# A change to a kernel

A Trainium2 kernel in raw Bass. Each change is traced through the code before it is run; then its result is given, and at the end why.

## The inputs

From the reference program:

~~~python
kernel_name = 'mk_dlrm_tower_d1_rec_r8_e3bb91'
~~~

The reference program's inputs, by name, type and shape:

~~~text
r_bottom_output: float32 [2048, 128]
ids: int32 [2048, 26]
tbl_0: float32 [125000, 128]
tbl_1: float32 [12500, 128]
tbl_2: float32 [12500, 128]
tbl_3: float32 [1000, 128]
tbl_4: float32 [1000, 128]
tbl_5: float32 [12500, 128]
tbl_6: float32 [1250, 128]
tbl_7: float32 [12500, 128]
tbl_8: float32 [12500, 128]
tbl_9: float32 [1000, 128]
tbl_10: float32 [1250, 128]
tbl_11: float32 [12500, 128]
tbl_12: float32 [12500, 128]
tbl_13: float32 [1000, 128]
tbl_14: float32 [1000, 128]
tbl_15: float32 [12500, 128]
tbl_16: float32 [1250, 128]
tbl_17: float32 [1000, 128]
tbl_18: float32 [1250, 128]
tbl_19: float32 [12500, 128]
tbl_20: float32 [1000, 128]
tbl_21: float32 [1000, 128]
tbl_22: float32 [1000, 128]
tbl_23: float32 [1000, 128]
tbl_24: float32 [1000, 128]
tbl_25: float32 [1000, 128]
W_top1: float32 [479, 512]
b_top1: float32 [512]
W_top2: float32 [512, 256]
b_top2: float32 [256]
W_top3: float32 [256, 1]
~~~

## The kernel

This version passes the check below.

~~~python
from contextlib import ExitStack
import concourse.bass as bass
from concourse import mybir
P = 128
D = 128
BATCH = 2048
TABLES = 26
SLOTS = TABLES + 1
BLOCK_TILES = 4
TILES = BATCH // P
BLOCKS = TILES // BLOCK_TILES
BLOCK = P * BLOCK_TILES
HIDDEN1, HIDDEN2 = 512, 256
M1, M2 = HIDDEN1 // P, HIDDEN2 // P
ONEHOT = [3, 4, 9, 13, 14, 17, 20, 21, 22, 23, 24]
LOOKUPS = (9, 10, 10, 9)
ALWAYS = min(LOOKUPS)
ONEHOT_ROWS = 1000
CHUNKS = 8
ACT_CHUNK = 5
DVE_PARTS = CHUNKS - 1
ROW_PARTS = ONEHOT_ROWS // CHUNKS
EVEN_PARTS = ROW_PARTS // 16 * 16
GATHERED = [f for f in range(TABLES) if f not in ONEHOT] + ONEHOT[:ALWAYS - 1:-1]
NG = TABLES - ALWAYS
SLOT_TABLES = GATHERED + ONEHOT[:ALWAYS]
SLOT_OF = [1 + SLOT_TABLES.index(f) for f in ONEHOT]
GROUP = 4
ROWS_RING = 2
FIRST_TILES = 2
HIGH_RING = 2
LOW_RING = 4
WANTED_RING = 3
PACK = 4
GRAM = SLOTS - 1
RUN = P // PACK
WIDE = PACK * GRAM
BANK = 512
BANK_GROUPS = 4
CHUNK_GROUPS = 2 * BANK_GROUPS
TILE_CHUNKS = RUN // CHUNK_GROUPS
FEATURE_RING = 5
PRODUCTS_RING = 2
LAST_ROW = (PACK - 1) * SLOTS + GRAM
PARTS = [(b, 0, BLOCK_TILES) for b in range(BLOCKS - 1)] + [(BLOCKS - 1, 0, 2), (BLOCKS - 1, 2, BLOCK_TILES)]
PAIR_TILES = 3
TRIPLES = [(24, 26), (21, 24), (18, 20), (15, 18), (12, 14), (9, 11), (6, 8), (3, 5), (1, 2)]
assert sum(n for _, n in TRIPLES) == P and all(n >= g + 2 for g, n in TRIPLES[:-1])
FIRST_ROW = [sum(n for _, n in TRIPLES[:i]) for i in range(len(TRIPLES))]
K1 = PAIR_TILES + 1
F32 = mybir.dt.float32
F32R = mybir.dt.float32r
I32 = mybir.dt.int32
ALU = mybir.AluOpType
ACT = mybir.ActivationFunctionType
def groups_of(t):
    n = TABLES - LOOKUPS[t // BLOCK_TILES]
    return [min(GROUP, n - g) for g in range(0, n, GROUP)]
LENGTH = {"lookup": 41, "gram": 16, "layer1": 27, "layer2": 52, "output": 10, "turn": 5}
GATHER_LENGTH = 13
GATHER_START = 60
def products_and_lookups():
    def gram(t):
        return [("gram", t, j) for j in range(TILE_CHUNKS)]
    def with_layers(t, part):
        g = gram(t)
        l = [("layer1", part, m) for m in range(M1)]
        return [g[0], l[0], g[1], *l[1:], g[2], ("layer2", part, 0), g[3], ("output", part, 0)]
    def spread(some, others):
        steps, taken = [], 0
        for i, step in enumerate(some):
            steps.append(step)
            upto = (i + 1) * len(others) // len(some)
            steps += others[taken:upto]
            taken = upto
        return steps
    def lookups(b):
        return [("lookup", b, i) for i in range(LOOKUPS[b])]
    steps = lookups(0)
    for b in range(BLOCKS - 1):
        t = b * BLOCK_TILES
        steps += gram(t)
        steps += with_layers(t + 1, b - 1) if b else gram(t + 1)
        some = lookups(b + 1)
        steps += gram(t + 2) + some[:2] + spread(some[2:-3], gram(t + 3)) + some[-3:]
    t, last = TILES - BLOCK_TILES, len(PARTS) - 1
    steps += gram(t) + with_layers(t + 1, last - 2) + gram(t + 2)
    for part in (last - 1, last):
        steps += [("layer1", part, m) for m in range(M1)] + [("layer2", part, 0), ("output", part, 0)]
        steps += gram(t + 3) if part < last else []
    return steps
def order():
    turns = [("turn", t, g) for t in range(TILES) for g in range(len(groups_of(t)))]
    steps, now, gathered = [], 0, GATHER_START
    grams = 0
    def turn():
        nonlocal now, gathered
        step = turns.pop(0)
        gathered += groups_of(step[1])[step[2]] * GATHER_LENGTH
        now = max(now, gathered) + LENGTH["turn"]
        steps.append(step)
    def rows_are_there():
        t, g = turns[0][1:]
        return t < grams // TILE_CHUNKS + FEATURE_RING and gathered + groups_of(t)[g] * GATHER_LENGTH <= now
    for step in products_and_lookups():
        if turns and rows_are_there():
            turn()
        while step[0] == "gram" and turns and turns[0][1] <= step[1]:
            turn()
        steps.append(step)
        now += LENGTH[step[0]]
        grams += step[0] == "gram"
    return steps
ORDER = order()
LOOKUP_STEPS = [step for step in ORDER if step[0] == "lookup"]
def accumulations():
    number = {}
    for kind, b, i in ORDER:
        if kind in ("lookup", "layer1", "output"):
            number[kind, b, i] = len(number)
        if kind == "layer2":
            for m in range(M2):
                number[kind, b, m] = len(number)
    return number
FILL = accumulations()
PAIRS_AFTER = {("lookup", b + 1, LOOKUPS[b + 1] - 2): b for b in range(BLOCKS - 1)}
PAIRS_AFTER["gram", TILES - 2, 1] = len(PARTS) - 2
def lookup_number(b, i):
    return sum(LOOKUPS[:b]) + i
def follows_layers(n):
    at = ORDER.index(LOOKUP_STEPS[n])
    before = ORDER.index(LOOKUP_STEPS[n - 1])
    return any(kind == "layer2" for kind, _, _ in ORDER[before:at])
def lookup_after_layers(b):
    at = ORDER.index(("layer2", b, 0))
    later = [n for n, step in enumerate(LOOKUP_STEPS) if ORDER.index(step) > at]
    return later[0] if later else None
def dlrm_tower(nc, xT, ids, onehot_ids, row_numbers, gathered, onehot_tables, w1, b1, w2, b2, w3, square, out):
    with ExitStack() as ctx:
        def sb(name, shape, dt=F32):
            return ctx.enter_context(nc.sbuf_tensor(name, shape, dt))
        def sb_as(raw_name, name, shape):
            with nc.sbuf_tensor(raw_name, shape, F32) as raw:
                pass
            return raw, sb(name, shape, F32R)
        def psum(name, shape):
            return ctx.enter_context(nc.psum_tensor(name, shape, F32))
        def sem(name):
            return ctx.enter_context(nc.semaphore(name))
        identity = sb("identity", [P, P])
        index = sb("index", [P, TILES, NG], I32)
        rows = sb("rows", [P, ROWS_RING, NG, D])
        features = sb("features", [P, FEATURE_RING, P // 2, SLOTS, 2])
        bottom = sb("bottom", [P, BLOCK])
        bottom_hi = sb("bottom_hi", [P, BLOCK], F32R)
        bottom_lo = sb("bottom_lo", [P, BLOCK], F32R)
        row_number = sb("row_number", [P, CHUNKS + 2])
        distance = sb("distance", [P, BLOCK])
        table_hi = sb("table_hi", [P, HIGH_RING, CHUNKS, D], F32R)
        table_raw, table_lo = sb_as("table_raw", "table_lo", [P, LOW_RING, CHUNKS, D])
        wanted = sb("wanted", [P, WANTED_RING, BLOCK], I32)
        products = sb("products", [P, PRODUCTS_RING, PACK, GRAM, RUN])
        pairs_hi = sb("pairs_hi", [P, BLOCK_TILES, PACK, PAIR_TILES, RUN], F32R)
        pairs, pairs_lo = sb_as("pairs", "pairs_lo", [P, BLOCK_TILES, PACK, PAIR_TILES, RUN])
        w1_hi = sb("w1_hi", [P, K1, HIDDEN1], F32R)
        w1_raw, w1_lo = sb_as("w1_raw", "w1_lo", [P, K1, HIDDEN1])
        w2_hi = sb("w2_hi", [P, M1, HIDDEN2], F32R)
        w2_raw, w2_lo = sb_as("w2_raw", "w2_lo", [P, M1, HIDDEN2])
        b1_sb = sb("b1_sb", [P, M1])
        b2_sb = sb("b2_sb", [P, M2])
        w3_sb = sb("w3_sb", [P, M2])
        h1_and, onehot = sb_as("h1", "onehot", [P, CHUNKS, BLOCK])
        h1 = h1_and[:, M1:2 * M1]
        h1_hi = onehot[:, 0:M1]
        h1_lo = onehot[:, M1:2 * M1]
        h2 = [pairs[:, :, :, 1 + m, :] for m in range(M2)]
        y_sb = sb("y_sb", [1, BLOCK])
        turned = psum("turned", [P, 2, GROUP, P])
        gram = psum("gram", [P, 2, 2, BANK])
        acc = psum("acc", [P, 2, BLOCK])
        index_landed = [sem(f"index_landed{h}") for h in range(2)]
        rows_landed = [[sem(f"rows_landed{r}_{g}") for g in range(-(-NG // GROUP))] for r in range(ROWS_RING)]
        bottom_landed = sem("bottom_landed")
        raw_landed = [sem(f"raw_landed{r}") for r in range(LOW_RING)]
        wanted_landed = [sem(f"wanted_landed{r}") for r in range(WANTED_RING)]
        w1_landed = sem("w1_landed")
        w2_landed = sem("w2_landed")
        small_landed = sem("small_landed")
        row_number_landed = sem("row_number_landed")
        square_landed = [sem(f"square_landed{r}") for r in range(PRODUCTS_RING)]
        pairs_landed = sem("pairs_landed")
        out_landed = sem("out_landed")
        identity_zero = sem("identity_zero")
        identity_ready = sem("identity_ready")
        transposed = sem("transposed")
        grammed = sem("grammed")
        onehot_used = sem("onehot_used")
        accumulated = sem("accumulated")
        turned_out = sem("turned_out")
        act_products = sem("act_products")
        acc_out = sem("acc_out")
        table_high = sem("table_high")
        distance_ready = sem("distance_ready")
        act_chunk_ready = sem("act_chunk_ready")
        weights_high = sem("weights_high")
        dve_products = sem("dve_products")
        table_split = sem("table_split")
        onehot_ready = sem("onehot_ready")
        weights_split = sem("weights_split")
        slot0_ready = sem("slot0_ready")
        bottom_high = sem("bottom_high")
        bottom_split = sem("bottom_split")
        pairs_high = sem("pairs_high")
        pairs_split = sem("pairs_split")
        h1_high = sem("h1_high")
        h1_split = sem("h1_split")
        ACT_CHUNKS = (1, 3)
        DVE_CHUNKS = tuple(j for j in range(TILE_CHUNKS) if j not in ACT_CHUNKS)
        def landings(ring, n):
            return 16 * (n // ring + 1)
        def groups_before(t):
            return sum(len(groups_of(s)) for s in range(t))
        def rows_count(t, g):
            return 16 * sum(groups_of(s)[g] for s in range(t % ROWS_RING, t + 1, ROWS_RING) if g < len(groups_of(s)))
        def chunks_taken(chunks, n):
            return sum(j % TILE_CHUNKS in chunks for j in range(n))
        def pieces(b):
            at = b * BLOCK_TILES % FEATURE_RING
            n = min(BLOCK_TILES, FEATURE_RING - at)
            return [(at, 0, n)] + ([(0, n, BLOCK_TILES - n)] if n < BLOCK_TILES else [])
        def slot_of(at, tiles, slot):
            return features[:, at:at + tiles, :, slot, :]
        def tiles(part, of):
            return of[:, PARTS[part][1]:PARTS[part][2]]
        def samples(part, of):
            return of[:, PARTS[part][1] * P:PARTS[part][2] * P]
        def width(part):
            return P * (PARTS[part][2] - PARTS[part][1])
        def at_least(eng, semaphore, count):
            if count > 0:
                eng.wait_ge(semaphore, count)
        def load_table(eng, n, i):
            of = onehot_tables[i].rearrange("(p c) d -> p c d", c=CHUNKS)
            for at in (slice(0, EVEN_PARTS), slice(EVEN_PARTS, ROW_PARTS)):
                eng.dma_start(table_raw[at, n % LOW_RING], of[at]).then_inc(raw_landed[n % LOW_RING], 16)
        def store_place(eng, t, s):
            b, q = divmod(t, BLOCK_TILES)
            eng.dma_start(square[b % 2, q, s],
                          products[SLOTS * s:SLOTS * s + GRAM, t % PRODUCTS_RING, s].rearrange("f g t -> f (g t)")
                          ).then_inc(square_landed[t % PRODUCTS_RING], 16)
        def load_triple(eng, part, i):
            (g, n), row, (b, first, end) = TRIPLES[i], FIRST_ROW[i], PARTS[part]
            eng.dma_start(pairs[row:row + n, first:end].rearrange("f q s k t -> f (q s) (k t)"),
                          square[b % 2, first:end, :, 0:n, (g - 1) * RUN:(g - 1 + PAIR_TILES) * RUN].rearrange(
                              "q s f n -> f (q s) n")).then_inc(pairs_landed, 16)
        block = ctx.enter_context(nc.Block())
        @block.sync
        def _(sp):
            def load_raw(n):
                b, i = LOOKUP_STEPS[n][1:]
                if n >= LOW_RING:
                    sp.wait_ge(accumulated, FILL[LOOKUP_STEPS[n - LOW_RING]] + 1)
                load_table(sp, n, i)
            def load_wanted(n):
                b, i = LOOKUP_STEPS[n][1:]
                if n >= WANTED_RING:
                    sp.wait_ge(onehot_ready, (n - WANTED_RING + 1) * DVE_PARTS)
                    sp.wait_ge(act_chunk_ready, n - WANTED_RING + 1)
                sp.dma_start(wanted[:, n % WANTED_RING, :],
                             onehot_ids[i:i + 1, b * BLOCK:(b + 1) * BLOCK].to_broadcast([P, BLOCK])
                             ).then_inc(wanted_landed[n % WANTED_RING], 16)
            def load_bottom(b):
                at_least(sp, bottom_split, b)
                sp.dma_start(bottom[:], xT[:, b * BLOCK:(b + 1) * BLOCK]).then_inc(bottom_landed, 16)
            def load_index(part):
                tiles = slice(0, FIRST_TILES) if part == 0 else slice(FIRST_TILES, TILES)
                sp.dma_start(index[:, tiles], ids[:, tiles]).then_inc(index_landed[part], 16)
            def store_products(t):
                sp.wait_ge(act_products, chunks_taken(ACT_CHUNKS, (t + 1) * TILE_CHUNKS))
                sp.wait_ge(dve_products, chunks_taken(DVE_CHUNKS, (t + 1) * TILE_CHUNKS))
                for s in range(PACK):
                    store_place(sp, t, s)
            def load_pairs(part):
                b, first, end = PARTS[part]
                for t in range(b * BLOCK_TILES + end - PRODUCTS_RING, b * BLOCK_TILES + end):
                    sp.wait_ge(square_landed[t % PRODUCTS_RING], (t // PRODUCTS_RING + 1) * PACK * 16)
                if part:
                    sp.wait_ge(acc_out, FILL["output", part - 1, 0] + 1)
                for i in range(len(TRIPLES)):
                    load_triple(sp, part, i)
            load_index(0)
            load_wanted(0)
            sp.dma_start(row_number[:], row_numbers).then_inc(row_number_landed, 16)
            load_raw(1)
            load_wanted(1)
            load_raw(2)
            load_index(1)
            load_wanted(2)
            load_raw(3)
            for kind, x, y in ORDER:
                if kind == "lookup":
                    n = lookup_number(x, y)
                    if n + WANTED_RING < len(LOOKUP_STEPS):
                        load_wanted(n + WANTED_RING)
                    if n + LOW_RING < len(LOOKUP_STEPS):
                        load_raw(n + LOW_RING)
                    if (x, y) == (0, 3):
                        load_bottom(0)
                if kind == "gram":
                    b, q = divmod(x, BLOCK_TILES)
                    if (x, y) == (0, 0):
                        sp.dma_start(w1_raw[:], w1).then_inc(w1_landed, 16)
                        sp.dma_start(w2_raw[:], w2).then_inc(w2_landed, 16)
                        for to, of in ((b1_sb, b1), (b2_sb, b2), (w3_sb, w3)):
                            sp.dma_start(to[:], of).then_inc(small_landed, 16)
                    if b < BLOCKS - 1 and (q, y) == (2, 0):
                        load_bottom(b + 1)
                    if y == TILE_CHUNKS - 1:
                        store_products(x)
                if (kind, x, y) in PAIRS_AFTER:
                    load_pairs(PAIRS_AFTER[kind, x, y])
                if (kind, x, y) == ("gram", TILES - 1, TILE_CHUNKS - 1):
                    load_pairs(len(PARTS) - 1)
            sp.wait_ge(out_landed, 16 * len(PARTS))
        @block.gpsimd
        def _(pool):
            pool.memset(identity[:], 0.0).then_inc(identity_zero, 1)
            pool.wait_ge(identity_zero, 1)
            pool.affine_select(out=identity[:], in_=identity[:], compare_op=ALU.not_equal, fill=1.0,
                               base=0, pattern=[[-1, P]], channel_multiplier=1).then_inc(identity_ready, 1)
            for t in range(TILES):
                if t in (0, FIRST_TILES):
                    pool.wait_ge(index_landed[0 if t == 0 else 1], 16)
                for g, size in enumerate(groups_of(t)):
                    if t >= ROWS_RING:
                        before = t - ROWS_RING
                        if g == 0:
                            pool.wait_ge(transposed, groups_before(before) + 2)
                        if g == 2:
                            pool.wait_ge(transposed, groups_before(before + 1))
                    for f in range(GROUP * g, GROUP * g + size):
                        pool.indirect_dma_start(
                            out=rows[:, t % ROWS_RING, f, :], out_offset=None, in_=gathered[f],
                            in_offset=bass.IndirectOffsetOnAxis(ap=index[:, t, f:f + 1], axis=0),
                        ).then_inc(rows_landed[t % ROWS_RING][g], 16)
        @block.tensor
        def _(pe):
            def lookup(b, i):
                n, fill = lookup_number(b, i), FILL["lookup", b, i]
                at_least(pe, acc_out, fill - 1)
                pe.wait_ge(table_split, n + 1)
                for c in range(CHUNKS):
                    if c != ACT_CHUNK:
                        pe.wait_ge(onehot_ready, n * DVE_PARTS + c + (1 if c < ACT_CHUNK else 0))
                    else:
                        pe.wait_ge(act_chunk_ready, n + 1)
                    to, of = acc[:, fill % 2, :], onehot[0:ROW_PARTS, c, :]
                    pe.matmul(to, table_hi[0:ROW_PARTS, n % HIGH_RING, c, :], of, start=(c == 0), stop=False)
                    last = pe.matmul(to, table_lo[0:ROW_PARTS, n % LOW_RING, c, :], of,
                                     start=False, stop=(c == CHUNKS - 1))
                    if c < CHUNKS - 1:
                        last.then_inc(onehot_used, 1)
                last.then_inc(accumulated, 1)
            def turn(t, g):
                n = groups_before(t) + g
                pe.wait_ge(rows_landed[t % ROWS_RING][g], rows_count(t, g))
                at_least(pe, turned_out, n - 1)
                for i in range(groups_of(t)[g]):
                    last = pe.transpose(turned[:, n % 2, i, :], rows[:, t % ROWS_RING, GROUP * g + i, :], identity[:])
                last.then_inc(transposed, 1)
            def gram_chunk(t, j):
                b, n = t // BLOCK_TILES, t * TILE_CHUNKS + j
                if j == 0:
                    pe.wait_ge(turned_out, groups_before(t + 1))
                    if t % BLOCK_TILES == 0:
                        pe.wait_ge(acc_out, FILL["lookup", b, LOOKUPS[b] - 1] + 1)
                        pe.wait_ge(slot0_ready, b + 1)
                at_least(pe, act_products, chunks_taken(ACT_CHUNKS, n - 1))
                at_least(pe, dve_products, chunks_taken(DVE_CHUNKS, n - 1))
                for i in range(CHUNK_GROUPS):
                    at = (i % BANK_GROUPS) * WIDE
                    a, e = divmod(j * CHUNK_GROUPS + i, 2)
                    of = features[:, t % FEATURE_RING, a * PACK:(a + 1) * PACK, :, e]
                    last = pe.matmul(gram[0:PACK * SLOTS, n % 2, i // BANK_GROUPS, at:at + WIDE],
                                     of.rearrange("d s f -> d (s f)"), of[:, :, 1:SLOTS], start=True, stop=True)
                last.then_inc(grammed, 1)
            def product(to, w_hi, w_lo, x_hi, x_lo, first, last):
                pe.matmul(to, w_hi, x_hi, start=first, stop=False)
                pe.matmul(to, w_hi, x_lo, start=False, stop=False)
                return pe.matmul(to, w_lo, x_hi, start=False, stop=last)
            def layer1(part, m):
                fill, at = FILL["layer1", part, m], slice(m * P, (m + 1) * P)
                to = acc[:, fill % 2, 0:width(part)]
                if m == 0:
                    pe.wait_ge(bottom_split, PARTS[part][0] + 1)
                    if part == 0:
                        pe.wait_ge(weights_split, 2)
                pe.wait_ge(acc_out, fill - 1)
                product(to, w1_hi[:, PAIR_TILES, at], w1_lo[:, PAIR_TILES, at],
                        samples(part, bottom_hi), samples(part, bottom_lo), True, False)
                for k in range(PAIR_TILES):
                    if m == 0:
                        pe.wait_ge(pairs_split, part * PAIR_TILES + k + 1)
                    last = product(to, w1_hi[:, k, at], w1_lo[:, k, at], tiles(part, pairs_hi)[:, :, :, k, :],
                                   tiles(part, pairs_lo)[:, :, :, k, :], False, k == PAIR_TILES - 1)
                last.then_inc(accumulated, 1)
            def layer2(part):
                fill, n = FILL["layer2", part, 0], width(part)
                pe.wait_ge(acc_out, fill)
                at = [slice(m * P, (m + 1) * P) for m in range(M2)]
                for k, m in [(k, m) for ks in (range(M1 - 1), (M1 - 1,)) for m in range(M2) for k in ks]:
                    if m == 0:
                        pe.wait_ge(h1_split, part * M1 + k + 1)
                    last = product(acc[:, (fill + m) % 2, 0:n], w2_hi[:, k, at[m]], w2_lo[:, k, at[m]],
                                   h1_hi[:, k, 0:n], h1_lo[:, k, 0:n], k == 0, k == M1 - 1)
                    if k == M1 - 1:
                        last.then_inc(accumulated, 1)
            def output_layer(part):
                fill = FILL["output", part, 0]
                pe.wait_ge(acc_out, max(fill - 1, FILL["layer2", part, M2 - 1] + 1))
                if part == 0:
                    pe.wait_ge(small_landed, 3 * 16)
                for k in range(M2):
                    last = pe.matmul(acc[0:1, fill % 2, 0:width(part)], w3_sb[:, k:k + 1], tiles(part, h2[k]),
                                     start=(k == 0), stop=(k == M2 - 1))
                last.then_inc(accumulated, 1)
            pe.wait_ge(identity_ready, 1)
            for kind, x, y in ORDER:
                if kind == "lookup":
                    lookup(x, y)
                elif kind == "turn":
                    turn(x, y)
                elif kind == "gram":
                    gram_chunk(x, y)
                elif kind == "layer1":
                    layer1(x, y)
                elif kind == "layer2":
                    layer2(x)
                else:
                    output_layer(x)
        def take_products(copy, t, j):
            first, n = j * CHUNK_GROUPS, t * TILE_CHUNKS + j
            return copy(
                products[0:LAST_ROW, t % PRODUCTS_RING, :, :, first:first + CHUNK_GROUPS].rearrange(
                    "f s g (k t) -> f (s g) k t", k=2),
                gram[0:LAST_ROW, n % 2, :, 0:BANK_GROUPS * WIDE].rearrange("f k (t n) -> f n k t", n=WIDE))
        @block.scalar
        def _(act):
            def turned_group(t, g):
                n, size = groups_before(t) + g, groups_of(t)[g]
                if g == 0 and t >= FEATURE_RING:
                    act.wait_ge(grammed, (t - FEATURE_RING + 1) * TILE_CHUNKS)
                act.wait_ge(transposed, n + 1)
                nc.scalar.copy(
                    features[:, t % FEATURE_RING, :, 1 + GROUP * g:1 + GROUP * g + size, :].rearrange("d u f e -> d f u e"),
                    turned[:, n % 2, 0:size, :].rearrange("d f (u e) -> d f u e", e=2)).then_inc(turned_out, 1)
            def products_out(t, j):
                act.wait_ge(grammed, t * TILE_CHUNKS + j + 1)
                at_least(act, square_landed[t % PRODUCTS_RING], (t // PRODUCTS_RING) * PACK * 16)
                take_products(nc.scalar.copy, t, j).then_inc(act_products, 1)
            def table_high_part(n):
                act.wait_ge(raw_landed[n % LOW_RING], 2 * landings(LOW_RING, n))
                if n >= HIGH_RING:
                    act.wait_ge(accumulated, FILL[LOOKUP_STEPS[n - HIGH_RING]] + 1)
                nc.scalar.copy(table_hi[0:ROW_PARTS, n % HIGH_RING], table_raw[0:ROW_PARTS, n % LOW_RING]).then_inc(
                    table_high, 1)
            def act_chunk(n):
                act.wait_ge(wanted_landed[n % WANTED_RING], landings(WANTED_RING, n))
                at_least(act, act_chunk_ready, n)
                nc.scalar.activation(distance[0:ROW_PARTS], wanted[0:ROW_PARTS, n % WANTED_RING], ACT.Abs,
                                     bias=row_number[0:ROW_PARTS, CHUNKS:CHUNKS + 1]).then_inc(distance_ready, 1)
                act.wait_ge(distance_ready, n + 1)
                if n and not follows_layers(n):
                    act.wait_ge(onehot_used, (n - 1) * DVE_PARTS + ACT_CHUNK + 1)
                nc.scalar.activation(onehot[0:ROW_PARTS, ACT_CHUNK, :], distance[0:ROW_PARTS], ACT.Relu,
                                     scale=-1.0, bias=row_number[0:ROW_PARTS, CHUNKS + 1:CHUNKS + 2]).then_inc(
                                         act_chunk_ready, 1)
            def looked_up(b, i):
                fill = FILL["lookup", b, i]
                act.wait_ge(accumulated, fill + 1)
                if i == 0 and b:
                    act.wait_ge(grammed, ((b + 1) * BLOCK_TILES - FEATURE_RING) * TILE_CHUNKS)
                for at, first, n in pieces(b):
                    last = nc.scalar.copy(slot_of(at, n, SLOT_OF[i]), acc[:, fill % 2, first * P:(first + n) * P].rearrange(
                        "d (q u e) -> d q u e", u=P // 2, e=2))
                last.then_inc(acc_out, 1)
            def relu1(part, m):
                fill, n = FILL["layer1", part, m], width(part)
                act.wait_ge(accumulated, fill + 1)
                nc.scalar.activation(h1[:, m, 0:n], acc[:, fill % 2, 0:n], ACT.Relu,
                                     bias=b1_sb[:, m:m + 1]).then_inc(acc_out, 1)
            def relu2(part):
                for m in range(M2):
                    fill = FILL["layer2", part, m]
                    act.wait_ge(accumulated, fill + 1)
                    nc.scalar.activation(tiles(part, h2[m]), acc[:, fill % 2, 0:width(part)].rearrange(
                        "d (q s t) -> d q s t", s=PACK, t=RUN), ACT.Relu, bias=b2_sb[:, m:m + 1]).then_inc(acc_out, 1)
            def output(part):
                fill, (b, first, end) = FILL["output", part, 0], PARTS[part]
                act.wait_ge(accumulated, fill + 1)
                at_least(act, out_landed, 16 * part)
                nc.scalar.copy(y_sb[:, 0:width(part)].rearrange("o (q a s e) -> o q s a e", q=end - first, s=PACK, e=2),
                               acc[0:1, fill % 2, 0:width(part)].rearrange("o (q s a e) -> o q s a e", q=end - first, s=PACK, e=2)
                               ).then_inc(acc_out, 1)
                act.wait_ge(acc_out, fill + 1)
                at = b * BLOCK + first * P
                act.dma_start(out[:, at:at + width(part)], y_sb[:, 0:width(part)]).then_inc(out_landed, 16)
            load_table(act, 0, 0)
            table_high_part(0)
            act.wait_ge(row_number_landed, 16)
            act_chunk(0)
            table_high_part(1)
            for kind, x, y in ORDER:
                if kind == "lookup":
                    n = lookup_number(x, y)
                    if n + 1 < len(LOOKUP_STEPS) and not follows_layers(n + 1):
                        act_chunk(n + 1)
                    looked_up(x, y)
                    if n + 2 < len(LOOKUP_STEPS):
                        table_high_part(n + 2)
                elif kind == "turn":
                    turned_group(x, y)
                elif kind == "gram":
                    if y in ACT_CHUNKS:
                        products_out(x, y)
                    if (x, y) == (1, 0):
                        act.wait_ge(w1_landed, 16)
                        nc.scalar.copy(w1_hi[:], w1_raw[:]).then_inc(weights_high, 1)
                    if (x, y) == (1, 2):
                        act.wait_ge(w2_landed, 16)
                        nc.scalar.copy(w2_hi[:], w2_raw[:]).then_inc(weights_high, 1)
                elif kind == "layer1":
                    if (x, y) == (0, 0):
                        act.wait_ge(small_landed, 3 * 16)
                    relu1(x, y)
                elif kind == "layer2":
                    relu2(x)
                    after = lookup_after_layers(x)
                    if after is not None:
                        act_chunk(after)
                else:
                    output(x)
        @block.vector
        def _(dve):
            def table_low_part(n):
                dve.wait_ge(table_high, n + 1)
                at = slice(0, ROW_PARTS)
                dve.tensor_tensor(table_lo[at, n % LOW_RING], table_raw[at, n % LOW_RING], table_hi[at, n % HIGH_RING],
                                  ALU.subtract).then_inc(table_split, 1)
            def build(n):
                dve.wait_ge(wanted_landed[n % WANTED_RING], landings(WANTED_RING, n))
                for c in range(CHUNKS):
                    if c == ACT_CHUNK:
                        continue
                    if n and not follows_layers(n):
                        if c < CHUNKS - 1:
                            dve.wait_ge(onehot_used, (n - 1) * DVE_PARTS + c + 1)
                        else:
                            dve.wait_ge(accumulated, FILL[LOOKUP_STEPS[n - 1]] + 1)
                    dve.tensor_scalar(onehot[0:ROW_PARTS, c, :], wanted[0:ROW_PARTS, n % WANTED_RING, :],
                                      row_number[0:ROW_PARTS, c:c + 1], None, ALU.is_equal).then_inc(onehot_ready, 1)
            def fill_slot0(b):
                dve.wait_ge(bottom_landed, 16 * (b + 1))
                at_least(dve, grammed, ((b + 1) * BLOCK_TILES - FEATURE_RING) * TILE_CHUNKS)
                of = bottom[:].rearrange("d (q s a e) -> d q a s e", q=BLOCK_TILES, s=PACK, e=2)
                for q in range(BLOCK_TILES):
                    tile = features[:, (b * BLOCK_TILES + q) % FEATURE_RING, :, 0, :]
                    last = dve.tensor_copy(tile.rearrange("d (a s) e -> d a s e", s=PACK), of[:, q])
                last.then_inc(slot0_ready, 1)
            def split_bottom(b):
                if b:
                    dve.wait_ge(accumulated, FILL["layer1", b - 1, M1 - 1] + 1)
                dve.tensor_copy(bottom_hi[:], bottom[:]).then_inc(bottom_high, 1)
                dve.wait_ge(bottom_high, b + 1)
                dve.tensor_tensor(bottom_lo[:], bottom[:], bottom_hi[:], ALU.subtract).then_inc(bottom_split, 1)
            def products_out(t, j):
                dve.wait_ge(grammed, t * TILE_CHUNKS + j + 1)
                at_least(dve, square_landed[t % PRODUCTS_RING], (t // PRODUCTS_RING) * PACK * 16)
                take_products(dve.tensor_copy, t, j).then_inc(dve_products, 1)
            def split_pairs(part):
                dve.wait_ge(pairs_landed, (part + 1) * len(TRIPLES) * 16)
                for k in range(PAIR_TILES):
                    raw, hi, lo = (tiles(part, of)[:, :, :, k, :] for of in (pairs, pairs_hi, pairs_lo))
                    dve.tensor_copy(hi, raw).then_inc(pairs_high, 1)
                    dve.wait_ge(pairs_high, part * PAIR_TILES + k + 1)
                    dve.tensor_tensor(lo, raw, hi, ALU.subtract).then_inc(pairs_split, 1)
            def split_h1(part, m):
                n = width(part)
                dve.wait_ge(acc_out, FILL["layer1", part, m] + 1)
                dve.tensor_copy(h1_hi[:, m, 0:n], h1[:, m, 0:n]).then_inc(h1_high, 1)
                dve.wait_ge(h1_high, part * M1 + m + 1)
                dve.tensor_tensor(h1_lo[:, m, 0:n], h1[:, m, 0:n], h1_hi[:, m, 0:n], ALU.subtract).then_inc(h1_split, 1)
            dve.wait_ge(row_number_landed, 16)
            build(0)
            table_low_part(0)
            for kind, x, y in ORDER:
                if kind == "lookup":
                    n = lookup_number(x, y)
                    if n + 1 < len(LOOKUP_STEPS):
                        table_low_part(n + 1)
                        if not follows_layers(n + 1):
                            build(n + 1)
                    if y == LOOKUPS[x] - 3:
                        fill_slot0(x)
                        if x == 0:
                            split_bottom(0)
                elif kind == "gram":
                    if y in DVE_CHUNKS:
                        products_out(x, y)
                    if (x, y) == (1, TILE_CHUNKS - 1):
                        dve.wait_ge(weights_high, 2)
                        dve.tensor_tensor(w1_lo[:], w1_raw[:], w1_hi[:], ALU.subtract).then_inc(weights_split, 1)
                        dve.tensor_tensor(w2_lo[:], w2_raw[:], w2_hi[:], ALU.subtract).then_inc(weights_split, 1)
                elif kind == "layer1":
                    if y == 0:
                        split_pairs(x)
                    split_h1(x, y)
                elif kind == "layer2":
                    dve.wait_ge(accumulated, FILL["layer2", x, M2 - 1] + 1)
                    after = lookup_after_layers(x)
                    if after is not None:
                        build(after)
                    if x < BLOCKS - 1:
                        split_bottom(x + 1)
def layer1_rows():
    import numpy as np
    feature = [0] + [1 + t for t in SLOT_TABLES]
    inputs = {}
    for f in range(SLOTS):
        for g in range(f + 1, SLOTS):
            inputs[f, g] = inputs[g, f] = len(inputs) // 2
    number = {(f, g): inputs[feature[f], feature[g]] for g in range(SLOTS) for f in range(g)}
    at = np.full((P, PAIR_TILES), -1)
    for (first, n), row in zip(TRIPLES, FIRST_ROW):
        for k in range(PAIR_TILES):
            for f in range(min(first + k, n)):
                at[row + f, k] = number.pop((f, first + k), -1)
    assert not number
    return at, len(inputs) // 2
def kernel(**inputs):
    import numpy as np
    import concourse.bacc as bacc
    from concourse.bass_utils import run_bass_kernel_spmd
    a = {name: np.asarray(v) for name, v in inputs.items()}
    at, pairs = layer1_rows()
    w1 = np.zeros((P, K1, HIDDEN1), np.float32)
    w1[:, :PAIR_TILES][at >= 0] = a["W_top1"][at[at >= 0]]
    w1[:, PAIR_TILES] = a["W_top1"][pairs:]
    row_numbers = np.arange(P * CHUNKS, dtype=np.float32).reshape(P, CHUNKS)
    row_numbers = np.concatenate([row_numbers, -row_numbers[:, ACT_CHUNK:ACT_CHUNK + 1], np.ones((P, 1), np.float32)], axis=1)
    arrays = {
        "in_xT": a["r_bottom_output"].reshape(TILES, RUN // 2, PACK, 2, D).transpose(4, 0, 2, 1, 3).reshape(D, BATCH),
        "in_ids": a["ids"][:, GATHERED].reshape(TILES, P, NG).transpose(1, 0, 2),
        "in_onehot_ids": a["ids"][:, ONEHOT].T,
        "in_row_numbers": row_numbers,
        "in_w1": w1,
        "in_b1": a["b_top1"].reshape(M1, P).T,
        "in_w2": a["W_top2"].reshape(M1, P, HIDDEN2).transpose(1, 0, 2),
        "in_b2": a["b_top2"].reshape(M2, P).T,
        "in_w3": a["W_top3"].reshape(M2, P).T,
    }
    for f in range(TABLES):
        arrays[f"in_tbl_{f}"] = a[f"tbl_{f}"]
    arrays = {name: np.ascontiguousarray(x) for name, x in arrays.items()}
    nc = bacc.Bacc("TRN2", target_bir_lowering=False, num_devices=1)
    ap = {name: nc.dram_tensor(name, x.shape, mybir.dt.from_np(x.dtype), kind="ExternalInput").ap()
          for name, x in arrays.items()}
    out = nc.dram_tensor("out", (BATCH, 1), F32, kind="ExternalOutput").ap()
    square = nc.dram_tensor("square", (2, BLOCK_TILES, PACK, GRAM, GRAM * RUN), F32, kind="Internal").ap()
    dlrm_tower(nc, ap["in_xT"], ap["in_ids"], ap["in_onehot_ids"], ap["in_row_numbers"],
               [ap[f"in_tbl_{f}"] for f in GATHERED], [ap[f"in_tbl_{f}"] for f in ONEHOT],
               ap["in_w1"], ap["in_b1"], ap["in_w2"], ap["in_b2"], ap["in_w3"], square,
               out.rearrange("n o -> o n"))
    r = run_bass_kernel_spmd(nc, [arrays], core_ids=[0])
    return r.results[0]["out"]
~~~

## The check

Each version is built for the chip and then run in the instruction-level simulator with its race detector on. The run must end, and the outputs must be finite and agree with the reference within bounds. A version can fail by a data race, a semaphore race, a deadlock, NaN or inf, wrong values, a read of memory that it has not written, or a refusal by the build. The simulator fills memory that was never written with NaN and refuses most reads of bytes that still belong to an earlier tile.

## Change 1, to the kernel above

~~~diff
--- before.py
+++ after.py
@@ -13,8 +13,8 @@
 HIDDEN1, HIDDEN2 = 512, 256
 M1, M2 = HIDDEN1 // P, HIDDEN2 // P
 ONEHOT = [3, 4, 9, 13, 14, 17, 20, 21, 22, 23, 24]
-LOOKUPS = (9, 10, 10, 9)
-ALWAYS = min(LOOKUPS)
+LOOKUPS = (10, 10, 10, 10)
+ALWAYS, MOST = min(LOOKUPS), max(LOOKUPS)
 ONEHOT_ROWS = 1000
 CHUNKS = 8
 ACT_CHUNK = 5
@@ -24,12 +24,12 @@
 GATHERED = [f for f in range(TABLES) if f not in ONEHOT] + ONEHOT[:ALWAYS - 1:-1]
 NG = TABLES - ALWAYS
 SLOT_TABLES = GATHERED + ONEHOT[:ALWAYS]
-SLOT_OF = [1 + SLOT_TABLES.index(f) for f in ONEHOT]
+LOOKED_AT = [1 + SLOT_TABLES.index(f) - (SLOTS - MOST) for f in ONEHOT[:MOST]]
 GROUP = 4
 ROWS_RING = 2
 FIRST_TILES = 2
 HIGH_RING = 2
-LOW_RING = 4
+LOW_RING = 3
 WANTED_RING = 3
 PACK = 4
 GRAM = SLOTS - 1
@@ -39,7 +39,7 @@
 BANK_GROUPS = 4
 CHUNK_GROUPS = 2 * BANK_GROUPS
 TILE_CHUNKS = RUN // CHUNK_GROUPS
-FEATURE_RING = 5
+FEATURE_RING = 4
 PRODUCTS_RING = 2
 LAST_ROW = (PACK - 1) * SLOTS + GRAM
 PARTS = [(b, 0, BLOCK_TILES) for b in range(BLOCKS - 1)] + [(BLOCKS - 1, 0, 2), (BLOCKS - 1, 2, BLOCK_TILES)]
@@ -56,39 +56,33 @@
 def groups_of(t):
     n = TABLES - LOOKUPS[t // BLOCK_TILES]
     return [min(GROUP, n - g) for g in range(0, n, GROUP)]
-LENGTH = {"lookup": 41, "gram": 16, "layer1": 27, "layer2": 52, "output": 10, "turn": 5}
-GATHER_LENGTH = 13
+LENGTH = {"lookup": 38, "gram": 16, "layer1": 27, "layer2": 52, "output": 15, "turn": 5, "place": 0}
+FIRST_LOOKUPS = 4
+GATHER_LENGTH = 14
 GATHER_START = 60
-def products_and_lookups():
-    def gram(t):
-        return [("gram", t, j) for j in range(TILE_CHUNKS)]
-    def with_layers(t, part):
-        g = gram(t)
-        l = [("layer1", part, m) for m in range(M1)]
-        return [g[0], l[0], g[1], *l[1:], g[2], ("layer2", part, 0), g[3], ("output", part, 0)]
-    def spread(some, others):
-        steps, taken = [], 0
-        for i, step in enumerate(some):
-            steps.append(step)
-            upto = (i + 1) * len(others) // len(some)
-            steps += others[taken:upto]
-            taken = upto
-        return steps
-    def lookups(b):
-        return [("lookup", b, i) for i in range(LOOKUPS[b])]
-    steps = lookups(0)
-    for b in range(BLOCKS - 1):
-        t = b * BLOCK_TILES
-        steps += gram(t)
-        steps += with_layers(t + 1, b - 1) if b else gram(t + 1)
-        some = lookups(b + 1)
-        steps += gram(t + 2) + some[:2] + spread(some[2:-3], gram(t + 3)) + some[-3:]
-    t, last = TILES - BLOCK_TILES, len(PARTS) - 1
-    steps += gram(t) + with_layers(t + 1, last - 2) + gram(t + 2)
-    for part in (last - 1, last):
-        steps += [("layer1", part, m) for m in range(M1)] + [("layer2", part, 0), ("output", part, 0)]
-        steps += gram(t + 3) if part < last else []
-    return steps
+def products_and_others():
+    def lookups(b, first, last):
+        return [("lookup", b, i) for i in range(first, last)]
+    def layers(part):
+        return [("layer1", part, m) for m in range(M1)] + [("layer2", part, 0), ("output", part, 0)]
+    steps = lookups(0, 0, LOOKUPS[0])
+    for b in range(BLOCKS):
+        first = b * BLOCK_TILES
+        steps += [("place", first + q, 0) for q in range(BLOCK_TILES)]
+        chunks = [("gram", first + q, j) for q in range(BLOCK_TILES) for j in range(TILE_CHUNKS)]
+        if b < BLOCKS - 1:
+            between = layers(b - 1) if b else [None] * len(layers(b))
+            others = lookups(b + 1, 0, FIRST_LOOKUPS) + between + lookups(b + 1, FIRST_LOOKUPS, LOOKUPS[b + 1])
+        else:
+            others = [None] * TILE_CHUNKS + layers(b - 1)
+        for chunk in chunks:
+            steps.append(chunk)
+            if others:
+                steps.append(others.pop(0))
+        steps += others
+    for part in range(BLOCKS - 1, len(PARTS)):
+        steps += layers(part)
+    return [step for step in steps if step]
 def order():
     turns = [("turn", t, g) for t in range(TILES) for g in range(len(groups_of(t)))]
     steps, now, gathered = [], 0, GATHER_START
@@ -102,7 +96,7 @@
     def rows_are_there():
         t, g = turns[0][1:]
         return t < grams // TILE_CHUNKS + FEATURE_RING and gathered + groups_of(t)[g] * GATHER_LENGTH <= now
-    for step in products_and_lookups():
+    for step in products_and_others():
         if turns and rows_are_there():
             turn()
         while step[0] == "gram" and turns and turns[0][1] <= step[1]:
@@ -123,8 +117,8 @@
                 number[kind, b, m] = len(number)
     return number
 FILL = accumulations()
-PAIRS_AFTER = {("lookup", b + 1, LOOKUPS[b + 1] - 2): b for b in range(BLOCKS - 1)}
-PAIRS_AFTER["gram", TILES - 2, 1] = len(PARTS) - 2
+PAIRS_AFTER = {("gram", (b + 1) * BLOCK_TILES, 1): b for b in range(BLOCKS - 1)}
+PAIRS_AFTER["gram", TILES - 1, 0] = len(PARTS) - 2
 def lookup_number(b, i):
     return sum(LOOKUPS[:b]) + i
 def follows_layers(n):
@@ -151,6 +145,7 @@
         index = sb("index", [P, TILES, NG], I32)
         rows = sb("rows", [P, ROWS_RING, NG, D])
         features = sb("features", [P, FEATURE_RING, P // 2, SLOTS, 2])
+        looked = sb("looked", [P, MOST, BLOCK])
         bottom = sb("bottom", [P, BLOCK])
         bottom_hi = sb("bottom_hi", [P, BLOCK], F32R)
         bottom_lo = sb("bottom_lo", [P, BLOCK], F32R)
@@ -208,6 +203,7 @@
         onehot_ready = sem("onehot_ready")
         weights_split = sem("weights_split")
         slot0_ready = sem("slot0_ready")
+        placed = sem("placed")
         bottom_high = sem("bottom_high")
         bottom_split = sem("bottom_split")
         pairs_high = sem("pairs_high")
@@ -224,12 +220,6 @@
             return 16 * sum(groups_of(s)[g] for s in range(t % ROWS_RING, t + 1, ROWS_RING) if g < len(groups_of(s)))
         def chunks_taken(chunks, n):
             return sum(j % TILE_CHUNKS in chunks for j in range(n))
-        def pieces(b):
-            at = b * BLOCK_TILES % FEATURE_RING
-            n = min(BLOCK_TILES, FEATURE_RING - at)
-            return [(at, 0, n)] + ([(0, n, BLOCK_TILES - n)] if n < BLOCK_TILES else [])
-        def slot_of(at, tiles, slot):
-            return features[:, at:at + tiles, :, slot, :]
         def tiles(part, of):
             return of[:, PARTS[part][1]:PARTS[part][2]]
         def samples(part, of):
@@ -296,7 +286,6 @@
             load_raw(2)
             load_index(1)
             load_wanted(2)
-            load_raw(3)
             for kind, x, y in ORDER:
                 if kind == "lookup":
                     n = lookup_number(x, y)
@@ -313,7 +302,7 @@
                         sp.dma_start(w2_raw[:], w2).then_inc(w2_landed, 16)
                         for to, of in ((b1_sb, b1), (b2_sb, b2), (w3_sb, w3)):
                             sp.dma_start(to[:], of).then_inc(small_landed, 16)
-                    if b < BLOCKS - 1 and (q, y) == (2, 0):
+                    if b < BLOCKS - 1 and (q, y) == (2, 3):
                         load_bottom(b + 1)
                     if y == TILE_CHUNKS - 1:
                         store_products(x)
@@ -369,12 +358,11 @@
                     last = pe.transpose(turned[:, n % 2, i, :], rows[:, t % ROWS_RING, GROUP * g + i, :], identity[:])
                 last.then_inc(transposed, 1)
             def gram_chunk(t, j):
-                b, n = t // BLOCK_TILES, t * TILE_CHUNKS + j
+                n = t * TILE_CHUNKS + j
                 if j == 0:
                     pe.wait_ge(turned_out, groups_before(t + 1))
-                    if t % BLOCK_TILES == 0:
-                        pe.wait_ge(acc_out, FILL["lookup", b, LOOKUPS[b] - 1] + 1)
-                        pe.wait_ge(slot0_ready, b + 1)
+                    pe.wait_ge(placed, t + 1)
+                    pe.wait_ge(slot0_ready, t + 1)
                 at_least(pe, act_products, chunks_taken(ACT_CHUNKS, n - 1))
                 at_least(pe, dve_products, chunks_taken(DVE_CHUNKS, n - 1))
                 for i in range(CHUNK_GROUPS):
@@ -436,7 +424,7 @@
                     layer1(x, y)
                 elif kind == "layer2":
                     layer2(x)
-                else:
+                elif kind == "output":
                     output_layer(x)
         def take_products(copy, t, j):
             first, n = j * CHUNK_GROUPS, t * TILE_CHUNKS + j
@@ -478,12 +466,17 @@
             def looked_up(b, i):
                 fill = FILL["lookup", b, i]
                 act.wait_ge(accumulated, fill + 1)
-                if i == 0 and b:
-                    act.wait_ge(grammed, ((b + 1) * BLOCK_TILES - FEATURE_RING) * TILE_CHUNKS)
-                for at, first, n in pieces(b):
-                    last = nc.scalar.copy(slot_of(at, n, SLOT_OF[i]), acc[:, fill % 2, first * P:(first + n) * P].rearrange(
-                        "d (q u e) -> d q u e", u=P // 2, e=2))
-                last.then_inc(acc_out, 1)
+                at_least(act, placed, b * BLOCK_TILES)
+                nc.scalar.copy(looked[:, LOOKED_AT[i], :], acc[:, fill % 2, :]).then_inc(acc_out, 1)
+            def place(t):
+                b, q = divmod(t, BLOCK_TILES)
+                if q == 0:
+                    act.wait_ge(acc_out, FILL["lookup", b, LOOKUPS[b] - 1] + 1)
+                at_least(act, grammed, (t - FEATURE_RING + 1) * TILE_CHUNKS)
+                first = MOST - LOOKUPS[b]
+                nc.scalar.copy(features[:, t % FEATURE_RING, :, SLOTS - LOOKUPS[b]:SLOTS, :].rearrange("d u f e -> d f u e"),
+                               looked[:, first:MOST, q * P:(q + 1) * P].rearrange("d f (u e) -> d f u e", e=2)
+                               ).then_inc(placed, 1)
             def relu1(part, m):
                 fill, n = FILL["layer1", part, m], width(part)
                 act.wait_ge(accumulated, fill + 1)
@@ -520,6 +513,8 @@
                         table_high_part(n + 2)
                 elif kind == "turn":
                     turned_group(x, y)
+                elif kind == "place":
+                    place(x)
                 elif kind == "gram":
                     if y in ACT_CHUNKS:
                         products_out(x, y)
@@ -538,7 +533,7 @@
                     after = lookup_after_layers(x)
                     if after is not None:
                         act_chunk(after)
-                else:
+                elif kind == "output":
                     output(x)
         @block.vector
         def _(dve):
@@ -559,14 +554,13 @@
                             dve.wait_ge(accumulated, FILL[LOOKUP_STEPS[n - 1]] + 1)
                     dve.tensor_scalar(onehot[0:ROW_PARTS, c, :], wanted[0:ROW_PARTS, n % WANTED_RING, :],
                                       row_number[0:ROW_PARTS, c:c + 1], None, ALU.is_equal).then_inc(onehot_ready, 1)
-            def fill_slot0(b):
+            def fill_slot0(t):
+                b, q = divmod(t, BLOCK_TILES)
                 dve.wait_ge(bottom_landed, 16 * (b + 1))
-                at_least(dve, grammed, ((b + 1) * BLOCK_TILES - FEATURE_RING) * TILE_CHUNKS)
-                of = bottom[:].rearrange("d (q s a e) -> d q a s e", q=BLOCK_TILES, s=PACK, e=2)
-                for q in range(BLOCK_TILES):
-                    tile = features[:, (b * BLOCK_TILES + q) % FEATURE_RING, :, 0, :]
-                    last = dve.tensor_copy(tile.rearrange("d (a s) e -> d a s e", s=PACK), of[:, q])
-                last.then_inc(slot0_ready, 1)
+                at_least(dve, grammed, (t - FEATURE_RING + 1) * TILE_CHUNKS)
+                dve.tensor_copy(features[:, t % FEATURE_RING, :, 0, :].rearrange("d (a s) e -> d a s e", s=PACK),
+                                bottom[:, q * P:(q + 1) * P].rearrange("d (s a e) -> d a s e", s=PACK, e=2)
+                                ).then_inc(slot0_ready, 1)
             def split_bottom(b):
                 if b:
                     dve.wait_ge(accumulated, FILL["layer1", b - 1, M1 - 1] + 1)
@@ -600,10 +594,10 @@
                         table_low_part(n + 1)
                         if not follows_layers(n + 1):
                             build(n + 1)
-                    if y == LOOKUPS[x] - 3:
-                        fill_slot0(x)
-                        if x == 0:
-                            split_bottom(0)
+                    if (x, y) == (0, LOOKUPS[0] - 3):
+                        split_bottom(0)
+                elif kind == "place":
+                    fill_slot0(x)
                 elif kind == "gram":
                     if y in DVE_CHUNKS:
                         products_out(x, y)
~~~

### Trace

1. The diff in order.
 - LOOKUPS becomes 10 everywhere, and MOST=10. LOOKED_AT replaces SLOT_OF.
 - LOW_RING goes 4→3 (`table_raw`/`table_lo`, `raw_landed`). FEATURE_RING goes 5→4.
 - The ORDER builder is rewritten and gains a "place" step. PAIRS_AFTER moves.
 - New buffer `looked` [128,10,512] and new semaphore `placed`. `pieces` and `slot_of` are removed.
 - SP: `load_raw(3)` is dropped from the start, and `load_bottom(b+1)` moves to gram (2,3).
 - PE: gram_chunk waits on `placed` and `slot0_ready` per tile.
 - ACT: `looked_up` writes `looked`; `place` copies to `features`.
 - DVE: `fill_slot0` becomes per tile and runs at "place"; `split_bottom(0)` stays at a lookup step, now alone.

2. Space, bytes per partition: identity 512, index 1024, rows 16384, features 4·13824=55296, looked 20480, three bottoms 6144, row_number 40, distance 2048, table_hi 8192, table_raw 12288, wanted 6144, products 26624, both pairs 12288, w1 16384, w2 8192, small ones 32, h1 16384, y_sb 2048. The sum is 210504. The Trainium skill gives about 208 KiB usable, so about 2,300 bytes remain, more than padding of the small tensors would take. PSUM is unchanged.

3. Slots. NG=16, so GATHERED is 15 tables plus table 24. Turned groups are 4,4,4,4 and write slots 1..16. LOOKED_AT[i] = 1+16+i-17 = i. `place` writes slots 17..26 from looked 0..9, and slot 0 comes from `fill_slot0`. All 27 slots are written. Its operands are [128,10,64,2] on both sides, in SBUF, fp32, legal for ScalarE.

4. ORDER. Block 0: the others are 4 lookups, 6 Nones and 6 lookups over 16 chunks. In block 1 the four lookups follow chunks 0..3, layer1 chunks 4..7, layer2 chunk 8, output chunk 9, and lookups 4..9 chunks 10..15. In block 3 layers(2) sit at chunks 4..9, and parts 3 and 4 follow all grams. PE's and ACT's chains end in `elif kind == "output"`, and no engine's chain has a bare `else` that would take "place".

5. Table ring of 3. ACT loads 0 and SP loads 1 and 2. At lookup n, `load_raw(n+3)` waits for lookup n accumulated, which is the last reader of slot n%3. `table_high_part(n+2)` needs raw n+2, whose load waits only for lookup n-1. No cycle.

6. Could `looked` be overwritten too soon? `at_least(act, placed, b * BLOCK_TILES)`: for b=1 the value is 4, and place(0..3) precede those lookups on ACT. `place` waits acc_out for the last lookup, number 9 of the block. Both directions are closed.

7. Feature ring of 4. place(4) and fill_slot0(4) wait grammed ≥ 4; tile 7 waits 16, and block 0's sixteen chunks precede it on PE. Turn t requires t < grams//4+4, matching `(t - FEATURE_RING + 1) * TILE_CHUNKS`. PE waits placed and slot0_ready ≥ t+1. No deadlock here.

8. Pairs. load_pairs(0) sits at gram (4,1), after the stores of tiles 2 and 3 and before layer1 at chunk 4. load_pairs(3) sits at gram (15,0), after the store of tile 14 may have been issued; can that store meet the wait for 7·64 on square_landed[0]? Its products waited square_landed[0] ≥ 7·64 first, so the increments from tile 12 are already all in. The output(2) wait is satisfied at chunk 9.

9. Overwriting bottom. load_bottom(1) at gram (2,3) of block 0 waits bottom_split ≥ 1, which split_bottom(0) raises before fill_slot0(0..3). Is the slot-0 read protected? SP has already passed store_products(1), waiting dve_products from copies that stand after fill_slot0(3) on DVE's strict FIFO. For b=2, bottom_split ≥ 3 comes from layer2(1) at chunk 8, before chunk 11. This holds.

10. Reading bottom. Formerly, at lookup (0, L-3), DVE ran `fill_slot0(x)`, beginning with `dve.wait_ge(bottom_landed, 16 * (b + 1))`, then `split_bottom(0)`. Now `if (x, y) == (0, LOOKUPS[0] - 3): split_bottom(0)` runs alone at (0,7). In `split_bottom`, the only leading wait is under `if b:`, so b=0 goes straight to `dve.tensor_copy(bottom_hi[:], bottom[:])`. The first DVE wait on bottom_landed is in fill_slot0(0), at the place step after lookup (0,9).

11. Could another wait order it? SP issues load_bottom(0) at lookup (0,3), after load_raw(6). DVE before the split waits table_high ≥ 9, wanted_landed[8%3] for build(8), onehot_used and accumulated. wanted 8 is issued at lookup 5, after the bottom DMA on the same queue, and raw 8 likewise. That shows only that the bottom DMA was issued. The Trainium skill says completion is not FIFO per issuing engine and that two DMAs on one queue are not ordered; only the completion semaphore says the data landed. No other consumer of bottom_landed exists. So the DMA write of `bottom` and the DVE read (also the subtract's read) are unordered.

12. Later blocks: split_bottom(1) is at layer2(0), after fill_slot0(4) waited 32; blocks 2 and 3 are alike. Only the first split is exposed. In simulated time about four lookups pass between the issue and the read, so the bytes probably have landed and values would likely be right; NaN or unwritten data is less likely than the detector's report.

13. Weighing: space fits, no deadlock was found, and the rings and slots close. The remaining fault is the missing order between load_bottom(0) and split_bottom(0), which exists on every schedule. The forecast is a data race on `bottom`.

Verdict before the run: it fails with a data race (chance of passing: 6 in 100).

### Result

The version passed the check.

## Why change 1 passed

A near version failed with a data race:

~~~text
RaceCondition: Single-core race (core 0)
WRITE(table_raw) without proper synchronization with prior op WRITE(table_raw) that updates raw_landed0 to 48, but this WRITE only waited on raw_landed0 >= 32. Both are SDMA packets (numbered per (queue, engine) ring, over the whole run, in the order their producers registered them): prior is packets on HWDGE queue of SP (qSPDynamicHW) engines 0,1,2,3,4,5,6,7,8,9,10,11,12,13,14,15 (#10 on engine 0); current is packets on HWDGE queue of SP (qSPDynamicHW) engines 0,1,2,3,4,5,6,7,8,9,10,11,12,13,14,15 (#13 on engine 0): same ring (engine 0), but no packet from #10 up to (not including) #13 carrie [cut]
[cut]
~~~

From that version to this one:

~~~diff
--- before.py
+++ after.py
@@ -14,5 +14,5 @@
 M1, M2 = HIDDEN1 // P, HIDDEN2 // P
 ONEHOT = [3, 4, 9, 13, 14, 17, 20, 21, 22, 23, 24]
-LOOKUPS = (9, 10, 10, 9)
+LOOKUPS = (10, 10, 10, 10)
 ALWAYS, MOST = min(LOOKUPS), max(LOOKUPS)
 ONEHOT_ROWS = 1000
@@ -59,5 +59,5 @@
 LENGTH = {"lookup": 38, "gram": 16, "layer1": 27, "layer2": 52, "output": 15, "turn": 5, "place": 0}
 FIRST_LOOKUPS = 4
-GATHER_LENGTH = 13
+GATHER_LENGTH = 14
 GATHER_START = 60
 def products_and_others():
@@ -72,5 +72,6 @@
         chunks = [("gram", first + q, j) for q in range(BLOCK_TILES) for j in range(TILE_CHUNKS)]
         if b < BLOCKS - 1:
-            others = lookups(b + 1, 0, FIRST_LOOKUPS) + (layers(b - 1) if b else []) + lookups(b + 1, FIRST_LOOKUPS, LOOKUPS[b + 1])
+            between = layers(b - 1) if b else [None] * len(layers(b))
+            others = lookups(b + 1, 0, FIRST_LOOKUPS) + between + lookups(b + 1, FIRST_LOOKUPS, LOOKUPS[b + 1])
         else:
             others = [None] * TILE_CHUNKS + layers(b - 1)
@@ -286,5 +287,4 @@
             load_index(1)
             load_wanted(2)
-            load_raw(3)
             for kind, x, y in ORDER:
                 if kind == "lookup":
~~~

The weakest place is `split_bottom(0)`, which now reads `bottom` with no wait on `bottom_landed`. Another landing orders it. SP issues `load_bottom(0)` at lookup (0,3), then `load_wanted(7)` at lookup 4 and `load_wanted(8)` at lookup 5. Before the split, DVE runs `build(7)` and `build(8)`, each waiting for `landings(3, n)` = 48 on its slot's semaphore. The Trainium skill's DMA page says each engine's increment lands only after every earlier write from that SDMA engine. Both transfers have 128 partitions, so both use all 16 engines, and a full count for wanted 7 proves `bottom` landed. This is likely why the detector accepted it.

The near version kept `load_raw(3)` before the loop while `load_raw(n + LOW_RING)` at lookup 0 loads table 3 again with a ring of 3. Slot 0 has 32 from table 0, and the first DMA of the load before the loop takes `raw_landed0` to 48. The second load waits only for lookup 0's accumulation, which implies 32: exactly the message's 48 against 32. The message also finds no packet on the ring to order #10 before #13. Dropping the line leaves one load per lookup, and each later load of a slot waits for the lookup that read it.

On a chip. No chip run of this version is shown, and a pass in the simulator leaves that open.

The trace in hindsight. Step 11 failed. It saw that `wanted` 8 was issued "after the bottom DMA on the same queue" and concluded: "That shows only that the bottom DMA was issued." It took "not FIFO per issuing engine" as the whole rule. That caution concerns a later DMA on fewer engines, and data descriptors without a semaphore. The same page says the increment follows all earlier writes of its engine, so the engine counts had to be compared: 128 partitions on both sides give 16 for each. DVE's `dve.wait_ge(wanted_landed[n % WANTED_RING], landings(WANTED_RING, n))` in `build(7)` already sufficed. Step 12's "Only the first split is exposed" and the race that step 13 forecasts fall with it, while step 13's findings on space, deadlock, rings and slots hold; the supposed fault is no fault in the passing version. Step 5 treated the load ring correctly but did not name the duplicate load that removing `load_raw(3)` avoids. The byte sum of 210504 recounts correctly.

To carry over. When a moved read loses its own DMA wait, look for a full-count wait on a later DMA on the same queue that uses every SDMA engine the first one used, since its increments follow the earlier writes. When a ring shrinks, recount the loads issued ahead of the loop against `n + LOW_RING` so that none is issued twice.
